# A change to a kernel

A Trainium2 kernel in raw Bass. Each change is traced through the code before it is run; then its result is given, and at the end why.

## The inputs

From the reference program:

~~~python
kernel_name = 'mk_rec_standalone_d1_rec_r8_f9ca40'
~~~

The reference program's inputs, by name, type and shape:

~~~text
r_user_idx: int32 [512]
r_context_idx: int32 [512, 3]
L0_rec_edge_index: int32 [2, 200000]
L0_rec_user_emb: float32 [12500, 32]
L0_rec_service_emb: float32 [6250, 32]
L0_rec_W1: float32 [32, 32]
L0_rec_b1: float32 [32]
L0_rec_W2: float32 [32, 32]
L0_rec_b2: float32 [32]
L0_rec_fc_W: float32 [128, 6250]
L0_rec_fc_b: float32 [6250]
~~~

## The kernel

This version passes the check below. Parts that the changes do not touch are left out, as marked.

~~~python
import concourse.bass as bass
from concourse import mybir
from contextlib import ExitStack
F32 = mybir.dt.float32
F16 = mybir.dt.float16
BF16 = mybir.dt.bfloat16
FP8 = mybir.dt.float8e4
I32 = mybir.dt.int32
I16 = mybir.dt.int16
U8 = mybir.dt.uint8
U16 = mybir.dt.uint16
U32 = mybir.dt.uint32
ALU = mybir.AluOpType
ACT = mybir.ActivationFunctionType
AX = mybir.AxisListType
P = 128
D = 32
D3 = 3 * D
N = 6250
NH = -(-N // P)
FULL = N // P
TAIL = N - FULL * P
NP = NH * P
E = 200000
EC = E // P
ET = E - EC * P
USED = EC + 1
JH = -(-USED // P)
T = JH * P
BATCH = 512
BB = BATCH // P
CTX = 3
USERS = 12500
BANK = 512
PLO = 7
LEVELS = 16
SUBC = 1 << (LEVELS - PLO)
NS = -(-T // SUBC)
NQ2 = NS // 2
FRONT = 2 * SUBC
GUARD = 1 << 29
K_DCH, K_BLK, K_DST = 21, 15, 7
PAD_KEY = GUARD | 63 << K_DCH | 63 << K_BLK
MULT = 4
LOW, HIGH, HW = 64, 100, 25
ROWS = 128
BCOL = 130
NBATCH = USED // BCOL
BUFS = 3
BMAX = USED - (NBATCH - 1) * BCOL
UNITS = 8
WORDS = HW
GC = 4
NG = -(-NH // GC)
PAIR = 8
BANKS = 6
SLOTS = 3
RING = 2 * GC
PACE = (-14, -8, -2, 4)
LAG = 3
RELATIVE_AT = ((3, 4, 5, 6), (4, 6, 8, 10))
TURN_X, COPY_X, LINEAR_X = 19, 20, 23
ONE8 = (0x42400000, 0x42E00000)
UNIT = 2.0 ** -9
ONE_BITS = 0x3F800000
TWOS = 0x40404040
SLOT_BYTES = NH * GC * P
OH_SIDE = 100 * P
OH_HALF = 2 * OH_SIDE
TURN_AT = 9
U = 8
GT = -(-USED // U) * U
TURNS_G = GT // U
def float_of_bits(bits):
    import numpy as np
    return float(np.array([bits], np.int32).view(np.float32)[0])
def sort_plan():
    plan, domain = [], "T"
    for level in range(1, LEVELS + 1):
        for bit in range(level - 1, -1, -1):
            d = "T" if bit < PLO else "J"
            if d != domain:
                plan.append(("turn", level, domain))
                domain = d
            plan.append(("stage", level, bit, bit == level - 1 and level > 1, d))
    return plan
def batch_cols(n):
    return n * BCOL, (n + 1) * BCOL if n < NBATCH - 1 else USED
def chunks_of(g):
    return GC if g else NH % GC
def first_chunk(g):
    return (g - 1) * GC if g else NH - NH % GC
def fetched_before(g):
    return g * GC - (GC - NH % GC) if g else 0
def ring_at(g, dd):
    n = (g % 2) * GC + GC - chunks_of(g) + dd
    return n, len([k for k in range(g % 2, g, 2) if dd >= chunks_of(g) - chunks_of(k)])
def scale_of(g):
    return 2.0 ** (86 - (first_chunk(g) >> 23 - K_DCH))
def tiles_of(g):
    return NH * chunks_of(g)
def bytes_of(g):
    return -(-tiles_of(g) // 2) * 2 * P
def pairs_of(g):
    return -(-tiles_of(g) // PAIR)
def first_half(g):
    return tiles_of(g) // 2 // PAIR * PAIR
def pairs_before(g):
    return sum(pairs_of(k) for k in range(g))
def gcn_kernel(nc, user_idx, context_idx, edge_index, user_emb, service_emb,
               W1, b1, W2, b2, fc_W, fc_b, out):
    table = nc.dram_tensor("context_table", (NP, D), F32).ap()
    spill = nc.dram_tensor("adjacency_spill", (NG, P, SLOT_BYTES), U8).ap()
    messages = nc.dram_tensor("message_table", (NP, D), F32).ap()
    ordered = nc.dram_tensor("ordered_keys", (T * P, 1), F32).ap()
    flag_table = nc.dram_tensor("flag_table", (P, 3), F32).ap()
    PLAN = sort_plan()
    CHUNKS = [(c, min(BANK, T - c)) for c in range(0, T, BANK)]
    NQ = len(CHUNKS)
    NCH = [(c, min(BANK, N - c)) for c in range(0, N, BANK)]
    ZC = [(c, min(16, NH - c)) for c in range(0, NH, 16)]
    ctx = ExitStack()
    with ctx:
        def sem(name):
            return ctx.enter_context(nc.semaphore(name))
        def sb(name, shape, dt):
            return ctx.enter_context(nc.sbuf_tensor(name, shape, dt))
# ... lines 128 to 152 left out
        neg_low = sb("neg_low", [P, NH], F32)
        octal = sb("octal", [P, NH * GC, 8], I16)
        zero_row = sb("zero_row", [1, BANK], BF16)
        W1b = sb("W1b", [P, P], F32)
# ... lines 157 to 173 left out
        worst = sb("worst", [1, 1], F32)
        y_s = sb("y_s", [P, 2, GC * D3], F32)
        xs = sb("xs", [P, 2, GC, D], F32)
        x_T = sb("x_T", [P, P], F32)
        uidx = sb("uidx", [P, BB], I32)
# ... lines 179 to 184 left out
        ARENA = 181888
        arena = sb("arena", [P, ARENA], U8)
        def at(offset, size, dt):
            return arena[:, offset:offset + size].bitcast(dt)
# ... lines 189 to 197 left out
        NT = NH * GC
# ... lines 199 to 215 left out
        PART_B = NH * 3 * D * 2
# ... lines 217 to 221 left out
        TB = T * 4
# ... lines 223 to 228 left out
        FREE = KEYS0 + 2 * TB
# ... lines 230 to 235 left out
        ROWS_B, COLS_B = ROWS * BMAX, P * BMAX
        rows_at, cols_at = [o, FREE, FREE + ROWS_B + COLS_B], [o + ROWS_B, FREE + ROWS_B, o + ROWS_B + COLS_B]
        assert o + ROWS_B + 2 * COLS_B + 2 * TB <= KEYS0 and FREE + 2 * ROWS_B + COLS_B <= X0_AT
        X_T = at(rows_at[BUFS - 1], BANK * 4, F32)
        rows32 = [at(k, ROWS_B, I32).rearrange("p (k i n) -> p i k n", k=4, n=BMAX) for k in rows_at]
# ... lines 241 to 249 left out
        def wide(k):
            return at(k * GT * 4, GT * 4, F32)
        def wide3(k):
            return wide(k).rearrange("p (h f) -> p h f", f=D)
# ... lines 254 to 266 left out
        OUT_W = [2 * BANK] * 5 + [N - 10 * BANK]
        OUT_AT = [sum(OUT_W[:k]) for k in range(len(OUT_W))]
        RES_B = max(OUT_W) * 4
        res = at(E0, 4 * RES_B, F32).rearrange("p (k n) -> p k n", k=4)
        featT = at(E0 + 4 * RES_B, BATCH * 4, F32)
        xt = at(E0 + 4 * RES_B + BATCH * 4, 4 * GC * D * 4, F32).rearrange("p (k h f) -> p k h f", k=4, f=D)
        pp = [ctx.enter_context(nc.psum_tensor(f"pp{k}", [P, 2 * BANK], F32)) for k in range(3)]
        psY = ctx.enter_context(nc.psum_tensor("psY", [P, BANK], F32))
        psX = ctx.enter_context(nc.psum_tensor("psX", [P, BANK], F32))
# ... lines 276 to 287 left out
        clipped, masked, picked, fields, made1, hot_ready = map(sem, ("clipped", "masked", "picked", "fields", "made1", "hot_ready"))
        filled, evicted, y_done, y_set, x_set, x_turned, x_copied, z_done, x_done = map(sem, ("filled", "evicted", "y_done", "y_set", "x_set", "x_turned", "x_copied", "z_done", "x_done"))
        blocks_zero, octal_set, w1_turned, w1_copied, w1_done, w1_set = map(sem, ("blocks_zero", "octal_set", "w1_turned", "w1_copied", "w1_done", "w1_set"))
        spilled = [sem(f"spilled{k}") for k in range(SLOTS)]
# ... lines 292 to 301 left out
        def walk(on_stage, on_turn):
            stages = turns = 0
            for n, step in enumerate(PLAN):
                if step[0] == "stage":
                    on_stage(step, n % 2, stages, turns)
                    stages += 1
                else:
                    on_turn(step, n % 2, stages, turns)
                    turns += 1
            return stages, turns
        skip = lambda *a: None
        STAGES, TURNS = walk(skip, skip)
        sorted_rows = keys[len(PLAN) % 2]
        rows = sorted_rows.rearrange("p (j t) -> p j t", t=P)
        TURN_STAGES = []
        walk(skip, lambda step, cur, stages, turns: TURN_STAGES.append(stages))
        LAST_TURN, DONE_TURN = TURNS - 1, TURNS - 2
        HIST_END = DONE_TURN - 2
        def share_of(total, turn_weight, stages, turns):
            end = TURN_STAGES[HIST_END] + turn_weight * HIST_END
            return min(total, -(-total * (stages + turn_weight * turns) // end))
        def units_by(stages, turns):
            return share_of(NBATCH * UNITS, 3, stages, turns)
        def words_by(stages, turns):
            return share_of(NBATCH * WORDS, 2, stages, turns)
        AHEAD = 7
        tiles_by = []
        for k in range(DONE_TURN + 1):
            early = TURN_STAGES[k] - AHEAD
            n = sum(t <= early for t in TURN_STAGES[:k])
            ready = min(units_by(early, n) // UNITS, words_by(early, max(n - 1, 0)) // WORDS)
            fit = tiles_by[-1] + 15 * (TURN_STAGES[k] - TURN_STAGES[k - 1]) + 20 if k else 14 * AHEAD
            tiles_by.append(min(fit, batch_cols(ready - 1)[1] if ready else 0))
        assert tiles_by[-1] == USED
        for k in range(DONE_TURN + 1):
            n = max(-(-units_by(TURN_STAGES[k], k + 1) // UNITS), -(-words_by(TURN_STAGES[k], k) // WORDS)) - 1
            assert n < BUFS or tiles_by[k] >= batch_cols(n - BUFS)[1], (k, n)
        def dis_w(c, w):
            return dis[:, c:c + w].rearrange("p (h o) -> p h o", o=1).to_broadcast((P, w, D))
        ORDER = [10, 11, 12] + list(range(9, -1, -1))
        KEPT = [g % SLOTS for g in ORDER[:3]] + [3, 4]
        place2 = [KEPT[i % 5] for i in range(NG)]
        NSPILL = NG - 3
        def adj_tile(slot, n):
            return adj8[slot][:, n // 2, :, n % 2]
        def write_out(eng, mine):
            out_v = out.rearrange("(p b) n -> p b n", b=BB)
            for n in range(mine, BB * len(OUT_W), 2):
                b, j = divmod(n, len(OUT_W))
                eng.wait_ge(fc_read, b * len(NCH) + sum(1 for c, w in NCH if c < OUT_AT[j] + OUT_W[j]))
                eng.dma_start(out_v[:, b, OUT_AT[j]:OUT_AT[j] + OUT_W[j]], res[:, n % 4, 0:OUT_W[j]]).then_inc(stored[n % 4], 16)
        block = ctx.enter_context(nc.Block())
        @block.sync
        def _(sp):
# ... lines 356 to 361 left out
            sp.wait_ge(blocks_zero, 1)
            for k in range(GC):
                sp.dma_start(W1b[k * D:(k + 1) * D, k * D:(k + 1) * D], W1).then_inc(weights_in, 16)
                sp.dma_start(W2b[k * D:(k + 1) * D, k * D:(k + 1) * D], W2).then_inc(weights_in, 16)
# ... lines 366 to 374 left out
            for j in range(JH):
                n = P if j < JH - 1 else P - 1
                sp.dma_start(follow[0:n, j, :], runs[j * P:j * P + n, :]).then_inc(follow_in, 16)
            sp.wait_ge(flags_set, 2)
# ... lines 379 to 381 left out
            for g in range(NSPILL):
                sp.wait_ge(evicted, pairs_before(g + 1))
                sp.dma_start(spill[g, :, 0:bytes_of(g)], at(adj_at[g % SLOTS], bytes_of(g), U8)).then_inc(spilled[g % SLOTS], 16)
            for k in range(SLOTS):
# ... lines 386 to 388 left out
            def load_fc(slot, what):
                tile = at(adj_at[slot], N * 4, F32)
                sp.dma_start(tile, fc_W if what == 0 else fc_b[None, :].to_broadcast((P, N))).then_inc(fc_in, 16)
            with sp.If(is_bad == 0):
                sp.wait_ge(filled, pairs_before(NG))
                for i in range(3, NG):
                    if i >= 5:
                        sp.wait_ge(y2_done, i - 4)
                    sp.dma_start(at(adj_at[place2[i]], bytes_of(ORDER[i]), U8), spill[ORDER[i], :, 0:bytes_of(ORDER[i])]).then_inc(loaded[place2[i]], 16)
                for k in range(2):
                    sp.wait_ge(y2_done, NG - 4 + k)
                    load_fc(place2[(NG + k) % 5], k)
            with sp.Else():
                sp.wait_ge(g_set, 1)
                for row, tile in ((1, g_int[0]), (0, g_src)):
                    sp.dma_start(tile[:, 0:EC], edge_index[row, 0:EC * P].rearrange("(p t) -> p t", p=P)).then_inc(g_edges, 16)
                    sp.dma_start(tile[0:ET, EC:EC + 1], edge_index[row, EC * P:E].rearrange("(p t) -> p t", t=1)).then_inc(g_edges, 16)
                for layer in range(2):
                    sp.wait_ge(g_x_ready, layer + 1)
                    sp.dma_start(messages.rearrange("(h l) f -> l h f", l=P), g_x).then_inc(g_table, 16)
                    sp.wait_ge(g_table, 16 * (layer + 1))
                sp.wait_ge(table_ready, NG)
                for k in range(2):
                    load_fc(place2[(NG + k) % 5], k)
            write_out(sp, 0)
            for k in range(4):
                sp.wait_ge(stored[k], 16 * len(range(k, BB * len(OUT_W), 4)))
        @block.gpsimd
        def _(pool):
            def iota(tile, pattern, base, mult):
                return nc.gpsimd.iota(tile, pattern=pattern, base=base, channel_multiplier=mult,
                                      allow_small_or_imprecise_dtypes=True)
            iota(iota_lo[:], [[1, P]], 0, 0)
            iota(chan_i[:], [[0, PLO]], 0, 1)
            iota(dch_i[:], [[1, NH]], 0, 0)
            iota(chan[:], [[0, 1]], 0, 1).then_inc(consts, 1)
            nc.gpsimd.memset(W1b[:], 0.0)
            nc.gpsimd.memset(W2b[:], 0.0).then_inc(blocks_zero, 1)
            pool.wait_ge(sorted_to, 2)
            for pad in cols_pad:
                ins = nc.gpsimd.memset(pad, 0)
            ins.then_inc(pads_zero, 1)
            iota(octal[:], [[0, NH * GC], [1, 8]], 0, 0).then_inc(octal_set, 1)
            pool.wait_ge(clamped, 1)
            for b in range(BB):
                nc.gpsimd.indirect_dma_start(feat[:, b, 0:D], None, user_emb,
                    bass.IndirectOffsetOnAxis(ap=ucl[:, b:b + 1], axis=0)).then_inc(users_in, 16)
            pool.wait_ge(windows, 1)
            pool.wait_ge(ordered_out, 32)
            for g in range(NG):
                for dd in range(chunks_of(g)):
                    d = first_chunk(g) + dd
                    k, _ = ring_at(g, dd)
                    if g >= 2 and dd == 0:
                        pool.wait_ge(masked, g - 1)
                    if g >= 2 and pairs_before(g - 2) + PACE[dd] > 0:
                        pool.wait_ge(filled, pairs_before(g - 2) + PACE[dd])
                    for q in range(NQ2):
                        nc.gpsimd.indirect_dma_start(gath[:, k, q, :], None, ordered,
                            bass.IndirectOffsetOnAxis(ap=window[:, q, d:d + 1], axis=0)).then_inc(gat[k], 16)
            pool.wait_ge(bad_set, 1)
            is_bad = nc.gpsimd.value_load(bad[:], min_val=0, max_val=1)
            with pool.If(is_bad == 1):
                pool.wait_ge(x_done, NG)
                iota(g_hi_wide, [[1, NH], [0, D]], 0, 0).then_inc(g_wide, 1)
                for layer in range(2):
                    pool.wait_ge(g_table, 16 * (layer + 1))
                    with pool.Fori(0, TURNS_G) as i:
                        pool.wait_ge(g_staged, i + (1 + layer * TURNS_G))
                        for j in range(U):
                            pool.wait_ge(g_slot_free, i * U + (j + 1 + layer * GT))
                            pool.sem_inc(g_turn, 1)
                            nc.gpsimd.indirect_dma_start(g_rows[j], None, messages,
                                bass.IndirectOffsetOnAxis(ap=g_stage[:, j:j + 1], axis=0)).then_inc(g_rows_in[j], 16)
            for k in range(4):
                pool.wait_ge(table_out[k], 16 * len(range(k, NG, 4)))
            for b in range(BB):
                for c in range(CTX):
                    nc.gpsimd.indirect_dma_start(feat[:, b, D * (c + 1):D * (c + 2)], None, table,
                        bass.IndirectOffsetOnAxis(ap=ccl[:, b * CTX + c:b * CTX + c + 1], axis=0)).then_inc(rows_in[b], 16)
        @block.scalar
        def _(act):
            act.dma_start(src_i[:, 0:EC], edge_index[0, 0:EC * P].rearrange("(p t) -> p t", p=P)).then_inc(edges_in, 16)
            for r in range(4):
                w = min(4, NG - 4 * r)
                c = min(4 * GC, NH - 4 * GC * r) * D
                act.wait_ge(w1_turned, r + 1)
                nc.scalar.copy(X_T[:, 0:w * P], pp[2][:, 0:w * P]).then_inc(w1_copied, 1)
                act.wait_ge(w1_done, r + 1)
                nc.scalar.copy(X0[:, 4 * GC * r:4 * GC * r + c // D, :].rearrange("p h f -> p (h f)"), pp[2][:, BANK:BANK + c]).then_inc(w1_set, 1)
            act.wait_ge(codes_set, 1)
            for j in range(4):
                ins = nc.scalar.activation(high4[:, j, :], high_i[:, 0:USED], ACT.Identity, bias=neg_place[:, j:j + 1])
            ins.then_inc(places_set, 1)
            act.wait_ge(places_set, 1)
            issued = [0]
            def steps(upto):
                while issued[0] < upto:
                    n, u = divmod(issued[0], WORDS)
                    c0, c1 = batch_cols(n)
                    if u == 0 and n >= BUFS:
                        act.wait_ge(batch_used, n - BUFS + 1)
                    ins = nc.scalar.activation(cols8[n % BUFS][:, 4 * u:4 * u + 4, 0:c1 - c0], high4[:, :, c0:c1], ACT.Sign,
                                               bias=neg_word[:, u:u + 1], saturate=False)
                    if u == WORDS - 1:
                        ins.then_inc(steps_ready, 1)
                    issued[0] += 1
            def on_turn(step, cur, stages, turns):
# ... lines 497 to 500 left out
                for q, (c, w) in enumerate(CHUNKS):
# ... lines 502 to 504 left out
                    elif half < P:
                        ins = nc.scalar.activation(dst[:, c:c + w], ps[q][:, 0:w], ACT.Copy,
                                                   scale=sign[:, level - PLO:level - PLO + 1])
                    else:
                        for b in range(w // P):
                            s = -1.0 if ((c // P + b) // (half // P)) % 2 else 1.0
                            ins = nc.scalar.mul(dst[:, c + b * P:c + (b + 1) * P], ps[q][:, b * P:(b + 1) * P], s)
                    ins.then_inc(moved, 1)
                if turns == DONE_TURN:
                    act.wait_ge(counted, 1)
                    nc.scalar.copy(sums_s[:], psY[:, 0:NS * ROWS]).then_inc(sums_set, 1)
                    act.wait_ge(root_in, 1)
                    nc.scalar.activation(dis[:], tmp49[:], ACT.Sqrt).then_inc(root_out, 1)
            walk(skip, on_turn)
            for k in range(3):
                act.wait_ge(rest_ready, k + 1)
                nc.scalar.copy(parts[0][:, :, k, :], X0).then_inc(part_out, 1)
            act.wait_ge(low_set, 1)
            for g in range(NG):
                d, w = first_chunk(g), chunks_of(g)
                ins = nc.scalar.mul(neg_low[:, d:d + w], low_key[:, d:d + w], -scale_of(g))
            ins.then_inc(low_set, 1)
            act.wait_ge(low_set, 2)
            def relative(g, dd):
                d = first_chunk(g) + dd
                k, used = ring_at(g, dd)
                tile = gath[:, k, :, :].rearrange("p q t -> p (q t)")
                act.wait_ge(gat[k], 16 * NQ2 * (used + 1))
                nc.scalar.activation(tile, tile, ACT.Identity, bias=neg_low[:, d:d + 1], scale=scale_of(g)).then_inc(clipped, 1)
            def set_y(g):
                act.wait_ge(y_done, g + 1)
                if g >= 2:
                    act.wait_ge(x_set, g - 1)
                w = chunks_of(g) * D3
                nc.scalar.copy(y_s[:, g % 2, 0:w], psY[:, 0:w]).then_inc(y_set, 1)
            def copy_x(g):
                act.wait_ge(x_turned, g + 1)
                if g:
                    act.wait_ge(z_done, g)
                w = chunks_of(g) * D
                nc.scalar.copy(x_T[0:w, :], psT[0:w, :]).then_inc(x_copied, 1)
            for g in range(2):
                for dd in range(chunks_of(g)):
                    relative(g, dd)
            for g in range(NG):
                if g >= SLOTS:
                    act.wait_ge(spilled[g % SLOTS], 16 * (g // SLOTS))
                    act.wait_ge(y_done, g - SLOTS + 1)
                if g == 2:
                    act.wait_ge(flags_set, 2)
                for k in range(pairs_of(g)):
                    gp = pairs_before(g) + k
                    n0, n1 = k * PAIR, min((k + 1) * PAIR, tiles_of(g))
                    m0, m1 = n0 // 2, -(-n1 // 2)
                    act.wait_ge(filled, gp + 1)
                    nc.scalar.copy(adj16[g % SLOTS][:, m0 * P:m1 * P], bank(gp)[:, 0:(m1 - m0) * P]).then_inc(evicted, 1)
                    if g and k == LAG - 1:
                        set_y(g - 1)
                    if g and k == COPY_X:
                        copy_x(g - 1)
                    if g + 2 < NG and k in RELATIVE_AT[g > 0]:
                        relative(g + 2, RELATIVE_AT[g > 0].index(k))
            set_y(NG - 1)
            copy_x(NG - 1)
            act.wait_ge(bad_set, 1)
            is_bad = nc.scalar.value_load(bad[:], min_val=0, max_val=1)
            def write_table(i, g):
                act.wait_ge(table_ready, i + 1)
                w = chunks_of(g)
                c = first_chunk(g)
                act.dma_start(table[c * P:(c + w) * P, :].rearrange("(h l) f -> l h f", l=P), xt[:, i % 4, 0:w, :]).then_inc(table_out[i % 4], 16)
            with act.If(is_bad == 0):
                for i, g in enumerate(ORDER):
                    write_table(i, g)
            with act.Else():
                for layer in range(2):
                    act.wait_ge(g_table, 16 * (layer + 1))
                    with act.Fori(0, TURNS_G) as i:
                        act.wait_ge(g_stage_free, i + (1 + layer * TURNS_G))
                        nc.scalar.copy(g_stage, g_src[:, bass.ds(i * U, U)]).then_inc(g_staged, 1)
                for g in range(NG):
                    write_table(g, g)
            write_out(act, 1)
        @block.vector
        def _(dve):
            n_chain = [0]
            def link(ins):
                n_chain[0] += 1
                ins.then_inc(chain, 1)
                dve.wait_ge(chain, n_chain[0])
            V = nc.vector
            V.memset(src_i[:, EC:T], 0)
            V.memset(X0[:, FULL, :], 0.0)
            V.memset(dst_i[:, EC:T], -P).then_inc(edges_set, 1)
            V.memset(zero_row[:], 0.0)
            dve.wait_ge(consts, 1)
            for q in range(PLO):
                V.tensor_scalar(bit_i[:, q:q + 1], chan_i[:, q:q + 1], q, 1, ALU.arith_shift_right, ALU.bitwise_and)
            V.tensor_scalar(neg_word[:], iota_lo[:, 0:HW], -4.0, 0.5, ALU.mult, ALU.add)
            V.tensor_scalar(neg_place[:], iota_lo[:, 0:4], -1.0, None, ALU.mult)
            link(V.tensor_scalar(diff[:], iota_lo[:], chan[:], None, ALU.subtract))
            V.tensor_scalar(ident[:], diff[:], 0.0, None, ALU.is_equal)
            V.tensor_scalar(guard_i[:], bit_i[:, 0:1], 31, GUARD, ALU.logical_shift_left, ALU.bitwise_or)
            link(V.tensor_scalar(sign[:], bit_i[:], -2.0, 1.0, ALU.mult, ALU.add))
            def late_constants():
                V.tensor_scalar(identb[:], diff[:], 0.0, UNIT, ALU.is_equal, ALU.mult)
                dve.wait_ge(weights_in, 16 * (2 * GC + 2))
                V.tensor_scalar(W2b[:], W2b[:], 1 / UNIT, None, ALU.mult)
                V.tensor_scalar(above[:], diff[:], 0.0, None, ALU.is_gt)
                V.tensor_scalar(same_block[:], diff[:], 64.0, None, ALU.is_equal)
                V.tensor_scalar(half2[:, 1:2], chan[:], 64.0, None, ALU.is_ge)
                V.tensor_scalar(half2[:, 0:1], chan[:], 64.0, None, ALU.is_lt)
                V.tensor_scalar(row_i[:, 0:1], chan_i[:, 0:1], 63, K_BLK, ALU.bitwise_and, ALU.logical_shift_left)
# ... lines 618 to 655 left out
            def histogram(upto):
                while issued[0] < upto:
                    n, u = divmod(issued[0], UNITS)
                    c0, c1 = batch_cols(n)
                    if u == 0 and n >= BUFS:
                        dve.wait_ge(batch_used, n - BUFS + 1)
                    if u == 0 and n == BUFS - 1:
                        dve.wait_ge(w1_set, 4)
                    ins = V.tensor_scalar(rows32[n % BUFS][:, u, :, 0:c1 - c0], bit4[:, :, c0:c1].bitcast(I32), abs(6 - u), TWOS,
                                          ALU.logical_shift_left if u <= 6 else ALU.arith_shift_right, ALU.bitwise_and)
                    if u == UNITS - 1:
                        ins.then_inc(words_ready, 1)
                    issued[0] += 1
            def exchange(o_low, o_high, low, high, turned_sign):
                if turned_sign:
                    V.scalar_tensor_tensor(out=o_low, in0=high, scalar=-1.0, in1=low, op0=ALU.mult, op1=ALU.min)
                    return V.scalar_tensor_tensor(out=o_high, in0=high, scalar=-1.0, in1=low, op0=ALU.mult, op1=ALU.max)
                V.tensor_tensor(o_low, low, high, ALU.min)
                return V.tensor_tensor(o_high, low, high, ALU.max)
            def clamp_indices():
                dve.wait_ge(heads_in, 32)
                for lo, cnt, src, dst, size in ((0, BB, uidx[:], ucl[:], USERS), (BB, BB * CTX, cidx[:].rearrange("p b c -> p (b c)"), ccl[:], N)):
                    f, g = idx_f[:, lo:lo + cnt], neg_f[:, lo:lo + cnt]
                    link(V.tensor_copy(f, src))
                    link(V.tensor_scalar(g, f, 0.0, float(size), ALU.is_lt, ALU.mult))
                    link(V.tensor_tensor(f, f, g, ALU.add))
                    link(V.tensor_scalar(f, f, 0.0, float(size - 1), ALU.max, ALU.min))
                    link(V.tensor_copy(dst, f))
                dve.sem_inc(clamped, 1)
            def glue_matrices():
                V.tensor_scalar(next_less[:], diff[:, 0:HIGH - 2], -1.0, None, ALU.is_equal)
                V.tensor_scalar(to_low[:, 0, :], ident[:], half2[:, 0:1], 0.25, ALU.mult, ALU.mult)
                V.tensor_scalar(to_low[:, 1, :], diff[:], 64.0, 0.25, ALU.is_equal, ALU.mult)
                V.tensor_scalar(to_block[:, 0, :], diff[:], -64.0, 0.25, ALU.is_equal, ALU.mult)
                link(V.tensor_scalar(to_block[:, 1, :], ident[:], half2[:, 1:2], 0.25, ALU.mult, ALU.mult))
                link(V.tensor_tensor(next_less[:], ident[:, 0:HIGH - 2], next_less[:], ALU.subtract))
# ... lines 692 to 715 left out
            GLUE_AT = {TURN_STAGES[DONE_TURN] + d: part for part, d in enumerate((2, 4, 6, 8))}
            def on_stage(step, cur, stages, turns):
# ... lines 718 to 722 left out
                dve.wait_ge(sorted_to, stages + 1)
                h = 1 << (bit if domain == "T" else bit - PLO)
                neg = mirror and domain == "J"
                way = slice(None, None, -1) if mirror else slice(None)
                def columns(c0, c1):
                    whole = (c1 - c0) // (2 * h)
# ... lines 729 to 734 left out
                    if rest:
                        w = max(rest - h, 0)
                        a = o + (h - w if mirror else 0)
                        if w:
                            ins = exchange(t[:, a:a + w], t[:, o + h:c1][:, way], s[:, a:a + w], s[:, o + h:c1][:, way], neg)
                        a, b = (o, o + min(rest, h) - w) if mirror or not w else (o + w, o + h)
                        if b > a:
                            ins = V.tensor_copy(t[:, a:b], s[:, a:b])
                    return ins
                to_turn = turns < TURNS and stages + 1 == TURN_STAGES[turns]
                from_turn = turns and stages == TURN_STAGES[turns - 1]
                if to_turn or from_turn:
                    if from_turn:
# ... lines 748 to 753 left out
                    ins = columns(FRONT, T)
                else:
                    ins = columns(0, T)
                ins.then_inc(sorted_to, 1)
# ... lines 758 to 772 left out
            def less_part(k):
                dve.wait_ge(part_out, k)
                V.tensor_tensor(X0, X0, parts[0][:, :, k - 1, :], ALU.subtract).then_inc(rest_ready, 1)
            def flag_rows():
                link(V.tensor_tensor(same, rows[:, :, MULT:P], rows[:, :, 0:P - MULT], ALU.is_equal))
                V.scalar_tensor_tensor(out=same, in0=rows[:, :, MULT:P], scalar=pad, in1=same, op0=ALU.is_lt, op1=ALU.mult,
                                       accum_out=flags[:, 1:2]).then_inc(flags_set, 1)
            def flag_ends():
                dve.wait_ge(follow_in, 16 * JH)
                link(V.tensor_tensor(same2, rows[:, :, P - MULT:P], follow, ALU.is_equal))
                V.scalar_tensor_tensor(out=same2, in0=follow, scalar=pad, in1=same2, op0=ALU.is_lt, op1=ALU.mult,
                                       accum_out=flags[:, 2:3]).then_inc(flags_set, 1)
# ... lines 785 to 788 left out
            def group_masks(g):
                w = chunks_of(g)
                k0, _ = ring_at(g, 0)
                dve.wait_ge(clipped, fetched_before(g + 1))
                if g >= 2:
                    dve.wait_ge(picked, fetched_before(g - 1))
                V.tensor_scalar(mk16[:, k0:k0 + w, :, :].rearrange("p k q t -> p (k q t)"), gath[:, k0:k0 + w, :, :].rearrange("p k q t -> p (k q t)"),
                                0.0, 32768.0, ALU.max, ALU.min).then_inc(masked, 1)
            def group_fields(g):
                nt = tiles_of(g)
                dve.wait_ge(picked, fetched_before(g + 1))
                if g:
                    dve.wait_ge(hot_ready, 2 * g)
                V.tensor_copy(code.bitcast(F32)[:, 0:nt], psX[:, 0:nt]).then_inc(fields, 1)
                dve.wait_ge(fields, g + 1)
                m = code[:, 0:nt]
                mid, top, one, place, mid2, top2 = (t[:, 0:nt] for t in (mid_i, top_i, one_i, place_i, mid_d, top_d))
                V.tensor_scalar(mid, m, 18, 7, ALU.arith_shift_right, ALU.bitwise_and)
                V.tensor_scalar(one, m, 10, 3 << 26, ALU.logical_shift_left, ALU.bitwise_and)
                V.tensor_scalar(top, m, 21, 3, ALU.arith_shift_right, ALU.bitwise_and)
                V.tensor_scalar(place, m, 3, 3 << 26, ALU.logical_shift_left, ALU.bitwise_and)
                link(V.tensor_scalar(mid2, m, 2, 7 << 23, ALU.arith_shift_right, ALU.bitwise_and))
                V.tensor_scalar(top2, m, 28, 7, ALU.arith_shift_right, ALU.bitwise_and)
                V.scalar_tensor_tensor(out=place, in0=place, scalar=float(ONE_BITS), in1=mid2, op0=ALU.add, op1=ALU.add)
                V.tensor_copy(mid_16[:, 0:nt, :], mid.rearrange("p (n o) -> p n o", o=1).to_broadcast((P, nt, 2)))
                for k in range(2):
                    ins = V.tensor_scalar(one[:, k::2], one[:, k::2], ONE8[k], None, ALU.bitwise_or)
                link(ins)
                V.tensor_tensor(octets[:, 0:nt, :].rearrange("p n (w k) -> p n w k", k=2), octal[:, 0:nt, :].rearrange("p n (w k) -> p n w k", k=2),
                                mid_16[:, 0:nt, :].rearrange("p n (o k) -> p n o k", o=1).to_broadcast((P, nt, 4, 2)), ALU.is_equal)
                for v in range(4):
                    V.scalar_tensor_tensor(out=quads[:, v, 0:nt], in0=top, scalar=float(v), in1=one.bitcast(F32), op0=ALU.is_equal, op1=ALU.mult)
                for v in range(4):
                    ins = V.scalar_tensor_tensor(out=bit32[:, v, 0:nt], in0=top2, scalar=float(v + 2), in1=place.bitcast(F32), op0=ALU.is_equal, op1=ALU.mult)
                ins.then_inc(made1, 1)
            def one_hots(g, h):
                ha, nt = first_half(g), tiles_of(g)
                a, b = (0, ha) if h == 0 else (ha, nt)
                if h == 0:
                    dve.wait_ge(made1, g + 1)
                if g:
                    dve.wait_ge(filled, pairs_before(g - 1) + first_half(g - 1) // PAIR if h == 0 else pairs_before(g))
                n = b - a
                V.tensor_tensor(src32[h][:, 0:n * 32].rearrange("p (n v w) -> p n v w", w=8, v=4),
                                octets[:, a:b, :].rearrange("p n (o w) -> p n o w", o=1).to_broadcast((P, n, 4, 8)),
                                quads[:, :, a:b].rearrange("p v (n o) -> p n v o", o=1).to_broadcast((P, n, 4, 8)), ALU.mult)
                for i in range(8):
                    ins = V.tensor_scalar(dst32[h][:, i, :, 0:n], bit32[:, :, a:b].bitcast(I32), abs(6 - i), TWOS,
                                          ALU.logical_shift_left if i <= 6 else ALU.arith_shift_right, ALU.bitwise_and)
                ins.then_inc(hot_ready, 1)
            def thirds_of(y, w):
                return y[:, 0:w * D3].rearrange("p (h k f) -> p h f k", k=3, f=D)
            def nodes_one(x, g, joined):
                c, w = first_chunk(g), chunks_of(g)
                joined(V.tensor_tensor(x, x, dis_w(c, w), ALU.mult))
                joined(V.tensor_tensor(x, x, bias[:, 0:1, :].to_broadcast((P, w, D)), ALU.add))
                return V.scalar_tensor_tensor(out=x, in0=x, scalar=0.0, in1=dis_w(c, w), op0=ALU.max, op1=ALU.mult)
            def post_sum(g):
                w = chunks_of(g)
                x = xs[:, g % 2, 0:w, :]
                dve.wait_ge(y_set, g + 1)
                link(V.tensor_reduce(x, thirds_of(y_s[:, g % 2, :], w), axis=AX.X, op=ALU.add))
                nodes_one(x, g, link).then_inc(x_set, 1)
            def split_z(g, joined, x):
                c, w = first_chunk(g), chunks_of(g)
                z = psZ[:, 0:w * D].rearrange("p (h f) -> p h f", f=D)
                for part in range(2):
                    joined(V.tensor_copy(parts[1][:, c:c + w, part, :], x if part else z))
                    joined(V.tensor_tensor(x, x if part else z, parts[1][:, c:c + w, part, :], ALU.subtract))
                return V.tensor_copy(parts[1][:, c:c + w, 2, :], x)
            def post_split(g):
                dve.wait_ge(z_done, g + 1)
                split_z(g, link, xs[:, g % 2, 0:chunks_of(g), :]).then_inc(x_done, 1)
            def set_bad():
                dve.wait_ge(flags_sum, 32)
                link(V.tensor_reduce(worst[:], flag_row, axis=AX.X, op=ALU.max))
                V.tensor_scalar(bad[:], worst[:], 0.0, None, ALU.is_gt).then_inc(bad_set, 1)
            group_masks(0)
            dve.wait_ge(octal_set, 1)
            group_fields(0)
            one_hots(0, 0)
            one_hots(0, 1)
            group_masks(1)
            group_fields(1)
            for g in range(NG):
                if g + 1 < NG:
                    one_hots(g + 1, 0)
                if g + 2 < NG:
                    group_masks(g + 2)
                if g:
                    post_split(g - 1)
                if g + 1 < NG:
                    one_hots(g + 1, 1)
                if g + 2 < NG:
                    group_fields(g + 2)
                if g == 0:
                    flag_ends()
                post_sum(g)
                if g == 2:
                    set_bad()
            post_split(NG - 1)
            is_bad = nc.vector.value_load(bad[:], min_val=0, max_val=1)
            def to_table(i, g, x, joined):
                w = chunks_of(g)
                joined(V.tensor_tensor(x, x, dis_w(first_chunk(g), w), ALU.mult))
                V.tensor_tensor(x, x, bias[:, 1:2, :].to_broadcast((P, w, D)), ALU.add).then_inc(table_ready, 1)
            with dve.If(is_bad == 0):
                for i, g in enumerate(ORDER):
                    x = xt[:, i % 4, 0:chunks_of(g), :]
                    if i >= 4:
                        dve.wait_ge(table_out[i % 4], 16 * (i // 4))
                    dve.wait_ge(y2_done, i + 1)
                    V.tensor_reduce(x, thirds_of(pp[i % 3], chunks_of(g)), axis=AX.X, op=ALU.add).then_inc(y2_read, 1)
                    dve.wait_ge(y2_read, i + 1)
                    to_table(i, g, x, link)
            with dve.Else():
                V.memset(g_zero, 0.0)
                V.memset(g_src[:, EC:GT], 0)
                V.memset(g_int[0][:, EC:GT], -P).then_inc(g_set, 1)
                dve.wait_ge(g_edges, 64)
                dve.wait_ge(g_set, 1)
                for k, (shift, mask, o) in enumerate(((0, P - 1, g_lo), (PLO, -1, g_hi))):
                    if k:
                        dve.wait_ge(g_parted, 2 * k)
                    V.tensor_scalar(g_int[1], g_int[0], shift, mask, ALU.arith_shift_right, ALU.bitwise_and).then_inc(g_parted, 1)
                    dve.wait_ge(g_parted, 2 * k + 1)
                    V.tensor_copy(o, g_int[1]).then_inc(g_parted, 1)
                dve.wait_ge(g_parted, 4)
                dve.wait_ge(g_wide, 1)
                n_g = [0]
                def joined(ins):
                    n_g[0] += 1
                    ins.then_inc(g_chain, 1)
                    dve.wait_ge(g_chain, n_g[0])
                for layer in range(2):
                    p = parts[layer]
                    V.tensor_tensor(g_x, p[:, :, 1, :], p[:, :, 2, :], ALU.add).then_inc(g_added, 1)
                    dve.wait_ge(g_added, layer + 1)
                    joined(V.tensor_tensor(g_x, g_x, p[:, :, 0, :], ALU.add))
                    V.tensor_scalar(g_x, g_x, UNIT, None, ALU.mult).then_inc(g_x_ready, 1)
                    with dve.Fori(0, TURNS_G) as i:
                        for j in range(U):
                            dve.wait_ge(g_rows_in[j], i * 16 + 16 * (1 + layer * TURNS_G))
# ... lines 932 to 943 left out
                    for g in range(NG):
                        c, w = first_chunk(g), chunks_of(g)
                        if layer == 0:
# ... lines 947 to 952 left out
                            joined(split_z(g, joined, x))
                        else:
                            x = xt[:, g % 4, 0:w, :]
                            if g >= 4:
# ... lines 957 to 960 left out
            def copy_features(b):
                dve.wait_ge(feat_T, b + 1)
                V.tensor_copy(featT[:, b * P:(b + 1) * P], psY[:, b % 2 * P:(b % 2 + 1) * P]).then_inc(feat_copied, 1)
# ... lines 964 to 966 left out
            for b in range(BB):
                for c, w in NCH:
                    if c == NCH[TURN_AT][0] and b + 1 < BB:
                        copy_features(b + 1)
                    dve.wait_ge(fc_mm, n + 1)
                    j = max(k for k in range(len(OUT_W)) if OUT_AT[k] <= c)
                    u = b * len(OUT_W) + j
                    if c == OUT_AT[j] and u >= 4:
                        dve.wait_ge(stored[u % 4], 16 * (u // 4))
                    V.tensor_tensor(res[:, u % 4, c - OUT_AT[j]:c - OUT_AT[j] + w], bank(n)[:, 0:w], fcb[:, c:c + w], ALU.add).then_inc(fc_read, 1)
                    n += 1
        @block.tensor
        def _(pe):
            MM = nc.tensor.matmul
            pe.wait_ge(sorted_to, 1)
            MM(psY[:, :], zero_row[0:1, 0:P], zero_row[0:1, :], start=True, stop=False)
            pe.wait_ge(nodes_in, 32)
            pe.wait_ge(weights_in, 16 * (2 * GC + 2))
            for r in range(4):
                mine = range(4 * r, min(4 * r + 4, NG))
                if r:
                    pe.wait_ge(w1_copied, r)
                for j in mine:
                    w = min(GC, NH - j * GC) * D
                    ins = nc.tensor.transpose(pp[2][0:w, (j - 4 * r) * P:(j - 4 * r + 1) * P],
                                              X0[:, j * GC:j * GC + w // D, :].rearrange("p h f -> p (h f)"), ident[:])
                ins.then_inc(w1_turned, 1)
                pe.wait_ge(w1_copied, r + 1)
                if r:
                    pe.wait_ge(w1_set, r)
                for j in mine:
                    w = min(GC, NH - j * GC) * D
                    ins = MM(pp[2][:, BANK + (j - 4 * r) * P:BANK + (j - 4 * r) * P + w], X_T[0:w, (j - 4 * r) * P:(j - 4 * r + 1) * P],
                             W1b[0:w, 0:w], start=True, stop=True)
# ... lines 1001 to 1017 left out
            def on_turn(step, cur, stages, turns):
# ... lines 1019 to 1033 left out
                if turns == DONE_TURN:
# ... lines 1035 to 1040 left out
                    for s in range(NS):
                        for k in range(2):
                            MM(psX[:, 0:NH], to_low[0:ROWS, k, :], halves[:, s, k, :], start=(s == 0 and k == 0), stop=(s == NS - 1 and k == 1))
                    for q in range(NQ2):
                        for h in range(2):
                            for k in range(2):
                                ins = MM(psX[:, 64 + 64 * q:64 + 64 * q + NH], to_block[0:ROWS, h, :], halves[:, 2 * q + h, k, :],
                                         start=(h == 0 and k == 0), stop=(h == 1 and k == 1))
                    ins.then_inc(glue_out, 1)
                    pe.wait_ge(glue_in, 2)
# ... lines 1051 to 1063 left out
            walk(skip, on_turn)
            def pick(g, dd):
                c = chunks_of(g)
                k, _ = ring_at(g, dd)
                pe.wait_ge(masked, g + 1)
                if dd == 0 and g:
                    pe.wait_ge(fields, g)
                if dd == 0 and g > 2:
                    pe.wait_ge(x_done, g - 2)
                o = psX[:, 0:NH * c].rearrange("p (b c) -> p b c", c=c)[:, :, dd]
                for q in range(NQ2):
                    ins = MM(o, mkb[:, k, q, :], same_bf[:], start=(q == 0), stop=(q == NQ2 - 1))
                ins.then_inc(picked, 1)
            def pair(g, k):
                gp = pairs_before(g) + k
                n0, n1 = k * PAIR, min((k + 1) * PAIR, tiles_of(g))
                ha = first_half(g)
                if gp >= BANKS:
                    pe.wait_ge(evicted, gp - BANKS + 1)
                if n0 == 0 or n0 == ha:
                    pe.wait_ge(hot_ready, 2 * g + (1 if n0 == 0 else 2))
                h, a = (0, 0) if n0 < ha else (1, ha)
                for n in range(n0, n1):
                    ins = MM(bank(gp)[:, (n - n0) // 2 * P:((n - n0) // 2 + 1) * P], src8[h][:, n - a, :], dst8[h][:, :, n - a, :],
                             start=n % 2 == 0, stop=n % 2 == 1 or n == n1 - 1)
                ins.then_inc(filled, 1)
            def stationary(layer, b):
                return parts[layer][:, b, :, :].rearrange("p k f -> p (k f)")
            def aggregate(g, k):
                c = chunks_of(g)
                pe.wait_ge(evicted, pairs_before(g) + k + 1)
                if k == 0 and g:
                    pe.wait_ge(y_set, g)
                for n in range(k * PAIR, min((k + 1) * PAIR, tiles_of(g))):
                    spread(psY, 0, g % SLOTS, n, c)
            def spread(tile, layer, slot, n, c):
                b, dd = divmod(n, c)
                MM(tile[:, dd * D3:(dd + 1) * D3], adj_tile(slot, n), features(layer, b), start=(n == 0), stop=False)
            def features(layer, b):
                return parts[layer][:, b, :, :].rearrange("p k f -> p (k f)")
            def own_rows(tile, layer, g):
                for dd in range(chunks_of(g)):
                    ins = MM(tile[:, dd * D3:(dd + 1) * D3], identb[:], features(layer, first_chunk(g) + dd), start=False, stop=(dd == chunks_of(g) - 1))
                return ins
            def turn_x(g):
                w = chunks_of(g) * D
                pe.wait_ge(x_set, g + 1)
                if g:
                    pe.wait_ge(x_done, g)
                nc.tensor.transpose(psT[0:w, :], xs[:, g % 2, 0:chunks_of(g), :].rearrange("p h f -> p (h f)"), ident[:]).then_inc(x_turned, 1)
            def linear_x(g):
                w = chunks_of(g) * D
                pe.wait_ge(x_copied, g + 1)
                MM(psZ[:, 0:w], x_T[0:w, :], W2b[0:w, 0:w], start=True, stop=True).then_inc(z_done, 1)
            for dd in range(chunks_of(0)):
                pick(0, dd)
            pe.wait_ge(part_out, 3)
            for g in range(NG):
                late = [(g - 1, pairs_of(g - 1) - LAG + k) for k in range(LAG)] if g else []
                mine = [(g, k) for k in range(pairs_of(g) - LAG)]
                for k in range(pairs_of(g)):
                    pair(g, k)
                    if k < LAG:
                        if g:
                            aggregate(*late[k])
                            if k == LAG - 1:
                                own_rows(psY, 0, g - 1).then_inc(y_done, 1)
                    elif k > LAG:
                        if k == LAG + 1:
                            aggregate(*mine[0])
                        aggregate(*mine[k - LAG])
                    if g + 1 < NG and 2 <= k < 2 + chunks_of(g + 1):
                        pick(g + 1, k - 2)
                    if g and k == TURN_X:
                        turn_x(g - 1)
                    if g and k == LINEAR_X:
                        linear_x(g - 1)
            g = NG - 1
            for k in range(pairs_of(g) - LAG, pairs_of(g)):
                aggregate(g, k)
            own_rows(psY, 0, g).then_inc(y_done, 1)
            pe.wait_ge(bad_set, 1)
            is_bad = nc.tensor.value_load(bad[:], min_val=0, max_val=1)
            with pe.If(is_bad == 0):
                for i, g in enumerate(ORDER):
                    c = chunks_of(g)
                    tile = pp[i % 3]
                    if i >= 3:
                        pe.wait_ge(y2_read, i - 2)
                        pe.wait_ge(loaded[place2[i]], 16 * (i // 5 + (1 if i % 5 >= 3 else 0)))
                    for b in range(NH):
                        if i == 0 and b == 8:
                            turn_x(NG - 1)
                        if i == 0 and b == 20:
                            linear_x(NG - 1)
                        if i == 0 and b % GC == 0:
                            pe.wait_ge(x_done, b // GC + 2 if b < NH - 1 else 1)
                        for dd in range(c):
                            spread(tile, 1, place2[i], b * c + dd, c)
                    own_rows(tile, 1, g).then_inc(y2_done, 1)
            with pe.Else():
                turn_x(NG - 1)
                linear_x(NG - 1)
                pe.wait_ge(g_set, 1)
                for layer in range(2):
                    pe.wait_ge(g_table, 16 * (layer + 1))
                    if layer == 0:
                        pe.sem_inc(g_mm, 2)
                        pe.sem_inc(g_slot_free, U)
                        pe.sem_inc(g_stage_free, 1)
                    for k, (c, w) in enumerate(ZC):
                        MM(ps[k][:, 0:w * D], g_zero[:, 0:P], g_zero[:, 0:w * D], start=True, stop=False)
                    with pe.Fori(0, TURNS_G) as i:
                        for j in range(U):
                            pe.wait_ge(g_spread_ready, i * U + (j + 1 + layer * GT))
                            for k, (c, w) in enumerate(ZC):
                                ins = MM(ps[k][:, 0:w * D], g_oh[j % 2], g_spread[j % 2][:, c:c + w, :].rearrange("p h f -> p (h f)"), start=False, stop=False)
                            ins.then_inc(g_mm, 1)
                    for k, (c, w) in enumerate(ZC):
                        ins = MM(ps[k][:, 0:w * D], g_zero[:, 0:P], g_zero[:, 0:w * D], start=False, stop=True)
                    ins.then_inc(g_summed, 1)
                    if layer == 0:
                        for g in range(NG):
                            w = chunks_of(g) * D
# ... lines 1188 to 1192 left out
            def turn_features(b):
                pe.wait_ge(rows_in[b], 16 * CTX)
                nc.tensor.transpose(psY[:, b % 2 * P:(b % 2 + 1) * P], feat[:, b, :], ident[:]).then_inc(feat_T, 1)
# ... lines 1196 to 1199 left out
            for b in range(BB):
                pe.wait_ge(feat_copied, b + 1)
                for c, w in NCH:
                    if c == NCH[TURN_AT][0] and b + 1 < BB:
                        turn_features(b + 1)
                    if n >= 6:
# ... lines 1206 to 1208 left out
_INS = ['r_user_idx', 'r_context_idx', 'L0_rec_edge_index', 'L0_rec_user_emb', 'L0_rec_service_emb',
        'L0_rec_W1', 'L0_rec_b1', 'L0_rec_W2', 'L0_rec_b2', 'L0_rec_fc_W', 'L0_rec_fc_b']
def kernel(**inputs):
# ... lines 1212 to 1217 left out
    for name in _INS:
        a = _np.ascontiguousarray(inputs[name])
        arrays[f"in_{name}_dram"] = a
        args.append(nc.dram_tensor(f"in_{name}_dram", a.shape, _mybir.dt.from_np(a.dtype), kind="ExternalInput").ap())
    args.append(nc.dram_tensor("out_dram", (BATCH, N), _mybir.dt.float32, kind="ExternalOutput").ap())
# ... lines 1223 to 1226 left out
~~~

## The check

Each version is built for the chip and then run in the instruction-level simulator with its race detector on. The run must end, and the outputs must be finite and agree with the reference within bounds. A version can fail by a data race, a semaphore race, a deadlock, NaN or inf, wrong values, a read of memory that it has not written, or a refusal by the build. The simulator fills memory that was never written with NaN and refuses most reads of bytes that still belong to an earlier tile.

## Change 1, to the kernel above

~~~diff
--- before.py
+++ after.py
@@ -57,9 +57,10 @@
 SLOTS = 3
 RING = 2 * GC
 PACE = (-14, -8, -2, 4)
+FIRST_PACE = {2: (1, 3, 5, 7), 3: (10, 14, 18, 22)}
 LAG = 3
-RELATIVE_AT = ((3, 4, 5, 6), (4, 6, 8, 10))
-TURN_X, COPY_X, LINEAR_X = 19, 20, 23
+RELATIVE_AT = (5, 8, 11, 14)
+TURN_X, COPY_X, LINEAR_X = 16, 17, 19
 ONE8 = (0x42400000, 0x42E00000)
 UNIT = 2.0 ** -9
 ONE_BITS = 0x3F800000
@@ -441,8 +442,8 @@
                     k, _ = ring_at(g, dd)
                     if g >= 2 and dd == 0:
                         pool.wait_ge(masked, g - 1)
-                    if g >= 2 and pairs_before(g - 2) + PACE[dd] > 0:
-                        pool.wait_ge(filled, pairs_before(g - 2) + PACE[dd])
+                    if g >= 2:
+                        pool.wait_ge(filled, FIRST_PACE[g][dd] if g in FIRST_PACE else pairs_before(g - 2) + PACE[dd])
                     for q in range(NQ2):
                         nc.gpsimd.indirect_dma_start(gath[:, k, q, :], None, ordered,
                             bass.IndirectOffsetOnAxis(ap=window[:, q, d:d + 1], axis=0)).then_inc(gat[k], 16)
@@ -562,8 +563,10 @@
                         set_y(g - 1)
                     if g and k == COPY_X:
                         copy_x(g - 1)
-                    if g + 2 < NG and k in RELATIVE_AT[g > 0]:
-                        relative(g + 2, RELATIVE_AT[g > 0].index(k))
+                    if g and g + 2 < NG and k in RELATIVE_AT:
+                        relative(g + 2, RELATIVE_AT.index(k))
+                    if g == 1 and k < GC:
+                        relative(2, k)
             set_y(NG - 1)
             copy_x(NG - 1)
             act.wait_ge(bad_set, 1)
@@ -873,11 +876,13 @@
             for g in range(NG):
                 if g + 1 < NG:
                     one_hots(g + 1, 0)
+                if g == 0:
+                    one_hots(1, 1)
                 if g + 2 < NG:
                     group_masks(g + 2)
                 if g:
                     post_split(g - 1)
-                if g + 1 < NG:
+                if g and g + 1 < NG:
                     one_hots(g + 1, 1)
                 if g + 2 < NG:
                     group_fields(g + 2)
~~~

### Trace

1. The diff, hunk by hunk.
   - Constants: adds `FIRST_PACE`. `RELATIVE_AT` becomes the flat tuple (5, 8, 11, 14). `TURN_X, COPY_X, LINEAR_X` become 16, 17, 19.
   - gpsimd: the `filled` wait before gathers into `gath` slots; groups 2 and 3 use `FIRST_PACE`.
   - scalar: moves the calls of `relative(g + 2, ...)`, which touch `gath`, `gat` and `clipped`. Group 2 goes from round 0 to round 1, at k = 0..3, after the eviction copy.
   - vector: `one_hots(1, 1)` goes ahead of `group_masks(2)`. This touches `src32[1]`, `dst32[1]`, `hot_ready`, `filled`, `clipped` and `masked`.

2. The sizes. NH = 49, GC = 4, NG = 13. `chunks_of(0)` = 1, all others 4. `tiles_of(0)` = 49, others 196. `pairs_of(0)` = 7, others 25. `pairs_before` for 1, 2, 3, 4 is 7, 32, 57, 82. `first_half(0)` = 24, so 3 pairs; for the others 96, so 12 pairs. `fetched_before(g)` = 4g - 3 for g > 0: 1, 5, 9, 13. Ring slots: group 0 uses 3, group 1 uses 4..7, group 2 uses 0..3, group 3 uses 4..7.

3. The gathers. For group 2 the queue waits `masked >= 1`, then `filled >= 1, 3, 5, 7`. For group 3 it waits `masked >= 2`, then `filled >= 10, 14, 18, 22`. For group 4 the expression gives 32 - 14 = 18, 24, 30, 36. Can the values for group 2 be reached? PE makes 7 fills in its round 0, whose picks are only `pick(1, 0..3)` at k = 2..5. Those wait `masked >= 2` and `fields >= 1`, both given by DVE's prologue. `filled` reaches 7, so all of group 2's gathers can be issued. Slot reuse is still covered: slot 3, last held by group 0, is rewritten only after `masked >= 1`, the increment of the instruction that read it.

4. DVE round 0. `one_hots(1, 0)` waits `made1 >= 2` (prologue `group_fields(1)`) and `filled >= 0 + 3`. `one_hots(1, 1)` waits `filled >= pairs_before(1)` = 7. Could that wait block on something behind it? PE's pairs 0..6 need `hot_ready` 1 and 2, from the prologue. Pair 6 has gp = 6, so it waits `evicted >= 1`, which ACT gives at its first round-0 copy. So `filled` reaches 7, `hot_ready` reaches 4, and DVE goes on. The hoist is sound: `src32[1]` is rewritten after all group 0 pairs completed, the same wait as before.

5. DVE then runs `group_masks(2)`. It waits `clipped, fetched_before(3)` = 9 and `picked >= fetched_before(1)` = 1, and its instruction gives `masked` its third increment. Who supplies nine `clipped`? Only `relative` increments it in the printed code. The scalar prologue `for g in range(2)` gives 1 + 4 = 5. The other four must be `relative(2, 0..3)`.

6. Where are those four now? In ACT's round 0, the line `if g and g + 2 < NG and k in RELATIVE_AT` is off, and `if g == 1` is off as well. So round 0 has only copies. In round 1, for each k, ACT first runs `act.wait_ge(filled, gp + 1)` with gp = 7 + k, then copies, then at k = 2 runs `set_y(0)`, and then `if g == 1 and k < GC: relative(2, k)`.
   - k = 0: `filled >= 8`, then `clipped` becomes 6.
   - k = 1: `filled >= 9`, `clipped` 7.
   - k = 2: `filled >= 10`, `set_y(0)`, `clipped` 8.
   - k = 3: `filled >= 11`, only then `clipped` 9.

7. Can PE give `filled` = 11 first? PE round 1:
   - k = 0: `pair(1, 0)`, `hot_ready >= 3` holds; `filled` 8. `aggregate(0, 4)` waits `evicted >= 5`; ACT gives it.
   - k = 1: `pair(1, 1)`, `filled` 9, `aggregate(0, 5)`.
   - k = 2: `pair(1, 2)`, `filled` 10, `aggregate(0, 6)`, then `own_rows` gives `y_done` 1. Next, still in this trip, `if g + 1 < NG and 2 <= k < 2 + chunks_of(g + 1)` holds for k = 2, so `pick(2, 0)` runs. It starts with `pe.wait_ge(masked, g + 1)`, that is `masked >= 3`.
   - k = 3: `pair(1, 3)` would make `filled` 11, but stands behind that wait in PE's stream.

8. Does any path break the ring? PE waits `masked` 3; DVE waits `clipped` 9 with 8 given; ACT waits `filled` 11 with 10 given; and the eleventh fill is behind PE's wait. `filled` is incremented only in `pair`, `masked` only in `group_masks`, as printed. DVE cannot pass `group_masks(2)`, since the wait is in its own program order. The TensorE reorder window of the Trainium skill's TensorE page pulls only LDWEIGHTS ahead; matmuls stay in program order, and `pair(1, 3)` comes after the wait in any case. The gathers are no help, as `relative(2, 3)` is not held by `gat[3]` but by the `filled` wait in front of it. Before the change `relative(2, 3)` stood at round 0, k = 6, needing `filled >= 7`, so the ring was open. The cycle is certain on any timing.

9. The remaining places. Later groups: `relative(3, 3)` at ACT round 1, k = 14, waits `filled >= 22`; its gather waits the same 22, and `pick(3, 0)` is at PE round 2, k = 2, well after. That would not close a ring, nor would group 4 (gather at `filled` 36, `relative(4, 3)` at 32 + 15 = 47).

10. The turns. `turn_x(g - 1)` at k = 16 needs `x_set` g, from `post_sum(g - 1)`, which stands behind `group_fields(g + 1)` needing picks at k = 2..5 of the same round. These are earlier than 16. `copy_x` at 17 needs `x_turned` from PE's k = 16; `linear_x` at 19 needs `x_copied` from ACT's k = 17, which needs `filled` for pair 17, issued before 19. No ring there, and the order turn, copy, linear is kept. For `psT` and `psZ` the waits are unchanged; their declarations are left out.

11. Weighing. The left-out lines (on_turn, on_stage, glue and others), as far as printed, do not touch `clipped`, `masked` or `filled`. No new unordered access was found ahead of the stall. The forecast is that PE, DVE and ACT will stop in round 1 with `filled` at 10, `clipped` at 8 and `masked` at 2, and that the run will not end.

Verdict before the run: it deadlocks (chance of passing: 2 in 100).

### Result

The version deadlocked.

~~~text
DeadlockException: Deadlock detected!
simulate(): machine quiescent with 17 timeline(s) still parked — deadlock:
  core 0 I-1325: parked on SemWait { wait: SyncWait { sync_type: semaphore, id: 150, ant_name: Some("filled"), wait_mode: sem_ge_imm, wait_value: Some(11), wait_reg: None }, receive_overhead_ns: 8 }
  core 0 I-291: parked on SemWait { wait: SyncWait { sync_type: semaphore, id: 150, ant_name: Some("filled"), wait_mode: sem_ge_imm, wait_value: Some(14), wait_reg: None }, receive_overhead_ns: 8 }
  core 0 I-3089: parked on SemWait { wait: SyncWait { sync_type: semaphore, id: 144, ant_name: Some("clipped"), wait_mode: sem_ge_imm, wait_value: Some(9), wait_reg: None }, receive_overhead_ns: 11 }
[cut]
~~~

## Trying a fix

Steps 6 to 8 found it: the two printed waits, `filled` for 11 (ACT, before `relative(2, 3)`) and `clipped` for 9 (`group_masks(2)`), are that ring. The pool's wait for 14 is fallout. All four `relative(2, ...)` calls must precede ACT's wait for 11.

~~~diff
--- before.py
+++ after.py
@@ -566,6 +566,7 @@
                     if g and g + 2 < NG and k in RELATIVE_AT:
                         relative(g + 2, RELATIVE_AT.index(k))
-                    if g == 1 and k < GC:
-                        relative(2, k)
+                    if g == 1 and k < GC // 2:
+                        relative(2, 2 * k)
+                        relative(2, 2 * k + 1)
             set_y(NG - 1)
             copy_x(NG - 1)
~~~

The four calls now end at k = 1, behind `filled` 9, and their gathers need at most 7. So `clipped` reaches 9, `masked` 3, and `pick(2, 0)` passes. `group_fields(2)` then needs picks up to k = 5, and `relative(3, 3)` needs `filled` 22, both within reach. Order on ACT and the count per slot stay the same. The main risk is a fault in the earlier x turns, hidden so far, since `psT` and `psZ` are declared in left-out lines. Chance of passing: 88 in 100.

The patched version passed the check.

The run confirms that the ring is open and shows no second fault in the simulator; the patched version was not run on a chip. The patch cures the fault, giving up the spacing of one `relative(2, ...)` per pair. "must precede" is too strong: later `pick(2, ...)` calls on PE would do too. The two printed waits are not the whole ring: its third link is PE's wait for `masked` 3 in `pick(2, 0)`, which is not among the printed messages and follows from the code. "Order on ACT" does not stay the same: two calls now precede the k = 2 copy and `set_y(0)`. The risk named for `psT` and `psZ` guessed at left-out lines.

## Why change 1 failed

Each engine's stream stops at an unmet wait, so an increment placed behind that wait cannot help to meet it. The rule comes from the code's own waits and program order. Before change 1, `relative(2, 3)` ran on ACT in round 0 at k = 6, needing only `filled` 7, which no group 2 pick delays. A chip would hang too (not run).

The trace in hindsight. Steps 5 to 8 decided it, and they hold. One detail of step 11 is false: it puts DVE's stop in round 1, but `group_masks(2)` is called in DVE's loop trip g = 0 (as steps 4 and 5 have it), so only PE and ACT stop in round 1. The counts it forecasts are not affected. Step 10 left the declarations of `psT` and `psZ` open; the patched version keeps the turn, copy and linear positions and passed, which settles them for the simulator only. Step 4's hoisted `one_hots(1, 1)` also stands unchanged in the patched version.

To carry over. When work is moved to a later place in a software pipeline spread over several engines, recount for each consumer that waits on it the producer counts reachable before that consumer's place in its own stream. Here the fourth `relative` needed a fill that PE issues only after the pick that depends on that `relative`.
